# Gated linear attention group loop: PE tile placement of scores and outputs, PSUM evacuation by halves, and the place of the state updates

A Trainium2 kernel in raw Bass, reviewed for correctness before it was run.

## The reference

~~~python
import numpy as np
import jax
import jax.numpy as jnp
def _softmax(x, axis=-1):
    return jax.nn.softmax(x, axis=axis)
def _gelu(x):
    return jax.nn.gelu(x, approximate=True)
def _silu(x):
    return jax.nn.silu(x)
def _sigmoid(x):
    return jax.nn.sigmoid(x)
def _layernorm(x, axis=-1, eps=1e-05):
    m = jnp.mean(x, axis=axis, keepdims=True)
    v = jnp.var(x, axis=axis, keepdims=True)
    return (x - m) / jnp.sqrt(v + eps)
def _scatter_add(tgt, idx, src, axis=0):
    return tgt.at[idx].add(src)
def _segment_sum(src, seg, n):
    return jax.ops.segment_sum(src, seg, n)
kernel_name = 'mk_seq_preln_d1_jaxref_r4_23611e'
def setup_inputs(seed: int=0):
    np.random.seed(seed)
    _w = jnp.asarray
    def _L0_attn_setup():
        import jax, jax.numpy as jnp
        import numpy as np
        import math
        NUM_HEADS = 4
        NUM_MEM = 4
        TOPK = 2
        CAPACITY = 0.5
        GATE_NORM = 16.0
        EPS = 1e-05
        B, S, D = (4, 512, 256)
        DK, DV = (128, 256)
        HDK, HDV = (DK // NUM_HEADS, DV // NUM_HEADS)
        LOW = 16
        def _transform(x, routing_mask, sel):
            b, s0, d = x.shape
            k = sel.shape[2]
            xr = jnp.repeat(x, k, axis=1)
            s = s0 * k
            mem_flat = sel.reshape(b, -1).reshape(-1)
            batch_idx = jnp.repeat(jnp.arange(b), s)
            combined = batch_idx * NUM_MEM + mem_flat
            sorted_idx = jnp.argsort(combined)
            x_sorted = xr.reshape(b * s, d)[sorted_idx]
            counts = routing_mask.sum(1)
            offset = jnp.cumsum(counts, axis=1)
            flat_off = (offset + jnp.arange(b)[:, None] * s).reshape(-1)
            cap_len = math.ceil(s0 * CAPACITY)
            prev = jnp.concatenate([jnp.zeros((1,), flat_off.dtype), flat_off[:-1]])
            idx = jnp.arange(cap_len)[None, :] + prev[:, None]
            trunc = idx + counts.reshape(-1)[:, None] - cap_len
            mask = (trunc < flat_off[:, None]) & (trunc >= 0) & (trunc >= prev[:, None])
            trunc = jnp.where(mask, trunc, 0)
            gathered = x_sorted[trunc.reshape(-1)]
            tx = gathered.reshape(b * NUM_MEM, cap_len, d) * mask[..., None]
            tx = tx.reshape(b, NUM_MEM, cap_len, d).transpose(1, 0, 2, 3)
            return (tx, trunc, sorted_idx, mask)
        def _reconstruct(ty, trunc, sorted_idx, rw, mask, b, s0):
            M, _, cap, H, dv = ty.shape
            g = ty.transpose(1, 0, 2, 3, 4).reshape(b * M * cap, H, dv)
            g = g * mask.reshape(-1)[:, None, None]
            res = jnp.zeros((b * s0 * TOPK, H, dv), ty.dtype).at[trunc.reshape(-1)].add(g)
            inv = jnp.argsort(sorted_idx)
            out = res[inv].reshape(b, s0, TOPK, H, dv)
            return (out * rw[..., None, None]).sum(2)
        def _gla(q, k, v, gk):
            def step(Smat, inp):
                qt, kt, vt, gt = inp
                Smat = Smat * jnp.exp(gt)[..., None] + kt[..., None] * vt[..., None, :]
                o = jnp.einsum('...k,...kv->...v', qt, Smat)
                return (Smat, o)
            S0 = jnp.zeros(q.shape[1:-1] + (q.shape[-1], v.shape[-1]), q.dtype)
            _, o = jax.lax.scan(step, S0, (q, k, v, gk))
            return o
        def _forward(x, w_gate, w_q, w_k, w_v, w_gk1, w_gk2, b_gk, w_ks, w_vs, w_gk1s, w_gk2s, b_gks, w_g, w_o, norm_w):
            b, s0, d = x.shape
            scale = HDK ** (-0.5)
            probs = jax.nn.softmax(x @ w_gate, -1)
            rw, sel = jax.lax.top_k(probs, TOPK)
            rw = rw / rw.sum(-1, keepdims=True)
            routing_mask = jax.nn.one_hot(sel, NUM_MEM, dtype=jnp.int32).sum(2)
            tx, trunc, sorted_idx, mask = _transform(x, routing_mask, sel)
            cap = tx.shape[2]
            q = jnp.einsum('mbtd,dk->mbtk', tx, w_q).reshape(NUM_MEM, b, cap, NUM_HEADS, HDK) * scale
            k = jnp.einsum('mbtd,mdk->mbtk', tx, w_k).reshape(NUM_MEM, b, cap, NUM_HEADS, HDK)
            v = jnp.einsum('mbtd,mdk->mbtk', tx, w_v).reshape(NUM_MEM, b, cap, NUM_HEADS, HDV)
            gk = jnp.einsum('mbtr,mrk->mbtk', jnp.einsum('mbtd,mdr->mbtr', tx, w_gk1), w_gk2) + b_gk[:, None, None, :]
            gk = (jax.nn.log_sigmoid(gk) / GATE_NORM).reshape(NUM_MEM, b, cap, NUM_HEADS, HDK)
            to_t = lambda a: jnp.moveaxis(a, 2, 0)
            o_mem = jnp.moveaxis(_gla(to_t(q), to_t(k), to_t(v), to_t(gk)), 0, 2)
            o_rout = _reconstruct(o_mem, trunc, sorted_idx, rw, mask, b, s0)
            qs = (x @ w_q).reshape(b, s0, NUM_HEADS, HDK) * scale
            ks = (x @ w_ks).reshape(b, s0, NUM_HEADS, HDK)
            vs = (x @ w_vs).reshape(b, s0, NUM_HEADS, HDV)
            gks = (jax.nn.log_sigmoid(x @ w_gk1s @ w_gk2s + b_gks) / GATE_NORM).reshape(b, s0, NUM_HEADS, HDK)
            tt = lambda a: jnp.moveaxis(a, 1, 0)
            o_sh = jnp.moveaxis(_gla(tt(qs), tt(ks), tt(vs), tt(gks)), 0, 1)
            o = o_rout + o_sh
            g = (x @ w_g).reshape(b, s0, NUM_HEADS, HDV)
            o = o * jax.lax.rsqrt(jnp.mean(o * o, -1, keepdims=True) + EPS) * norm_w
            o = o * (g * jax.nn.sigmoid(g))
            return o.reshape(b, s0, DV) @ w_o
        key = jax.random.key(seed)
        ks = jax.random.split(key, 17)
        n = lambda i, shp: 0.02 * jax.random.normal(ks[i], shp, dtype=jnp.float32)
        return {'x': jax.random.normal(ks[0], (B, S, D), dtype=jnp.float32), 'w_gate': n(1, (D, NUM_MEM)), 'w_q': n(2, (D, DK)), 'w_k': n(3, (NUM_MEM, D, DK)), 'w_v': n(4, (NUM_MEM, D, DV)), 'w_gk1': n(5, (NUM_MEM, D, LOW)), 'w_gk2': n(6, (NUM_MEM, LOW, DK)), 'b_gk': n(7, (NUM_MEM, DK)), 'w_ks': n(8, (D, DK)), 'w_vs': n(9, (D, DV)), 'w_gk1s': n(10, (D, LOW)), 'w_gk2s': n(11, (LOW, DK)), 'b_gks': n(12, (DK,)), 'w_g': n(13, (D, DV)), 'w_o': n(14, (DV, D)), 'norm_w': jnp.ones((HDV,), dtype=jnp.float32)}
    _L0_attn_in = _L0_attn_setup()
    def _L0_ffn_setup():
        import jax, jax.numpy as jnp
        import numpy as np
        CAPACITY_FACTOR = 1.0
        key = jax.random.key(seed)
        ks = jax.random.split(key, 5)
        B, S, D, E, F = (2, 512, 256, 8, 1024)
        x = jax.random.normal(ks[0], (B, S, D), dtype=jnp.float32)
        Ws = jax.random.normal(ks[1], (D, E), dtype=jnp.float32) * (1.0 / np.sqrt(D))
        bs = jnp.zeros((E,), dtype=jnp.float32)
        W1 = jax.random.normal(ks[2], (E, D, F), dtype=jnp.float32) * (1.0 / np.sqrt(D))
        b1 = jnp.zeros((E, F), dtype=jnp.float32)
        W2 = jax.random.normal(ks[3], (E, F, D), dtype=jnp.float32) * (1.0 / np.sqrt(F))
        b2 = jnp.zeros((E, D), dtype=jnp.float32)
        return {'x': x, 'Ws': Ws, 'bs': bs, 'W1': W1, 'b1': b1, 'W2': W2, 'b2': b2}
    _L0_ffn_in = _L0_ffn_setup()
    _d = {'L0_attn_x': _L0_attn_in['x'], 'L0_attn_w_gate': _L0_attn_in['w_gate'], 'L0_attn_w_q': _L0_attn_in['w_q'], 'L0_attn_w_k': _L0_attn_in['w_k'], 'L0_attn_w_v': _L0_attn_in['w_v'], 'L0_attn_w_gk1': _L0_attn_in['w_gk1'], 'L0_attn_w_gk2': _L0_attn_in['w_gk2'], 'L0_attn_b_gk': _L0_attn_in['b_gk'], 'L0_attn_w_ks': _L0_attn_in['w_ks'], 'L0_attn_w_vs': _L0_attn_in['w_vs'], 'L0_attn_w_gk1s': _L0_attn_in['w_gk1s'], 'L0_attn_w_gk2s': _L0_attn_in['w_gk2s'], 'L0_attn_b_gks': _L0_attn_in['b_gks'], 'L0_attn_w_g': _L0_attn_in['w_g'], 'L0_attn_w_o': _L0_attn_in['w_o'], 'L0_attn_norm_w': _L0_attn_in['norm_w'], 'L0_ffn_Ws': _L0_ffn_in['Ws'], 'L0_ffn_bs': _L0_ffn_in['bs'], 'L0_ffn_W1': _L0_ffn_in['W1'], 'L0_ffn_b1': _L0_ffn_in['b1'], 'L0_ffn_W2': _L0_ffn_in['W2'], 'L0_ffn_b2': _L0_ffn_in['b2']}
    _x0 = _d['L0_attn_x']
    _d['L0_attn_x'] = jax.random.normal(jax.random.fold_in(jax.random.key(seed), 1), (8, 512, 256), dtype=_x0.dtype)
    del _x0
    return _d
def reference(L0_attn_x, L0_attn_w_gate, L0_attn_w_q, L0_attn_w_k, L0_attn_w_v, L0_attn_w_gk1, L0_attn_w_gk2, L0_attn_b_gk, L0_attn_w_ks, L0_attn_w_vs, L0_attn_w_gk1s, L0_attn_w_gk2s, L0_attn_b_gks, L0_attn_w_g, L0_attn_w_o, L0_attn_norm_w, L0_ffn_Ws, L0_ffn_bs, L0_ffn_W1, L0_ffn_b1, L0_ffn_W2, L0_ffn_b2):
    def _L0_attn_ref(x, w_gate, w_q, w_k, w_v, w_gk1, w_gk2, b_gk, w_ks, w_vs, w_gk1s, w_gk2s, b_gks, w_g, w_o, norm_w):
        import jax, jax.numpy as jnp
        import numpy as np
        import math
        NUM_HEADS = 4
        NUM_MEM = 4
        TOPK = 2
        CAPACITY = 0.5
        GATE_NORM = 16.0
        EPS = 1e-05
        B, S, D = (4, 512, 256)
        DK, DV = (128, 256)
        HDK, HDV = (DK // NUM_HEADS, DV // NUM_HEADS)
        LOW = 16
        def _transform(x, routing_mask, sel):
            b, s0, d = x.shape
            k = sel.shape[2]
            xr = jnp.repeat(x, k, axis=1)
            s = s0 * k
            mem_flat = sel.reshape(b, -1).reshape(-1)
            batch_idx = jnp.repeat(jnp.arange(b), s)
            combined = batch_idx * NUM_MEM + mem_flat
            sorted_idx = jnp.argsort(combined)
            x_sorted = xr.reshape(b * s, d)[sorted_idx]
            counts = routing_mask.sum(1)
            offset = jnp.cumsum(counts, axis=1)
            flat_off = (offset + jnp.arange(b)[:, None] * s).reshape(-1)
            cap_len = math.ceil(s0 * CAPACITY)
            prev = jnp.concatenate([jnp.zeros((1,), flat_off.dtype), flat_off[:-1]])
            idx = jnp.arange(cap_len)[None, :] + prev[:, None]
            trunc = idx + counts.reshape(-1)[:, None] - cap_len
            mask = (trunc < flat_off[:, None]) & (trunc >= 0) & (trunc >= prev[:, None])
            trunc = jnp.where(mask, trunc, 0)
            gathered = x_sorted[trunc.reshape(-1)]
            tx = gathered.reshape(b * NUM_MEM, cap_len, d) * mask[..., None]
            tx = tx.reshape(b, NUM_MEM, cap_len, d).transpose(1, 0, 2, 3)
            return (tx, trunc, sorted_idx, mask)
        def _reconstruct(ty, trunc, sorted_idx, rw, mask, b, s0):
            M, _, cap, H, dv = ty.shape
            g = ty.transpose(1, 0, 2, 3, 4).reshape(b * M * cap, H, dv)
            g = g * mask.reshape(-1)[:, None, None]
            res = jnp.zeros((b * s0 * TOPK, H, dv), ty.dtype).at[trunc.reshape(-1)].add(g)
            inv = jnp.argsort(sorted_idx)
            out = res[inv].reshape(b, s0, TOPK, H, dv)
            return (out * rw[..., None, None]).sum(2)
        def _gla(q, k, v, gk):
            def step(Smat, inp):
                qt, kt, vt, gt = inp
                Smat = Smat * jnp.exp(gt)[..., None] + kt[..., None] * vt[..., None, :]
                o = jnp.einsum('...k,...kv->...v', qt, Smat)
                return (Smat, o)
            S0 = jnp.zeros(q.shape[1:-1] + (q.shape[-1], v.shape[-1]), q.dtype)
            _, o = jax.lax.scan(step, S0, (q, k, v, gk))
            return o
        def _forward(x, w_gate, w_q, w_k, w_v, w_gk1, w_gk2, b_gk, w_ks, w_vs, w_gk1s, w_gk2s, b_gks, w_g, w_o, norm_w):
            b, s0, d = x.shape
            scale = HDK ** (-0.5)
            probs = jax.nn.softmax(x @ w_gate, -1)
            rw, sel = jax.lax.top_k(probs, TOPK)
            rw = rw / rw.sum(-1, keepdims=True)
            routing_mask = jax.nn.one_hot(sel, NUM_MEM, dtype=jnp.int32).sum(2)
            tx, trunc, sorted_idx, mask = _transform(x, routing_mask, sel)
            cap = tx.shape[2]
            q = jnp.einsum('mbtd,dk->mbtk', tx, w_q).reshape(NUM_MEM, b, cap, NUM_HEADS, HDK) * scale
            k = jnp.einsum('mbtd,mdk->mbtk', tx, w_k).reshape(NUM_MEM, b, cap, NUM_HEADS, HDK)
            v = jnp.einsum('mbtd,mdk->mbtk', tx, w_v).reshape(NUM_MEM, b, cap, NUM_HEADS, HDV)
            gk = jnp.einsum('mbtr,mrk->mbtk', jnp.einsum('mbtd,mdr->mbtr', tx, w_gk1), w_gk2) + b_gk[:, None, None, :]
            gk = (jax.nn.log_sigmoid(gk) / GATE_NORM).reshape(NUM_MEM, b, cap, NUM_HEADS, HDK)
            to_t = lambda a: jnp.moveaxis(a, 2, 0)
            o_mem = jnp.moveaxis(_gla(to_t(q), to_t(k), to_t(v), to_t(gk)), 0, 2)
            o_rout = _reconstruct(o_mem, trunc, sorted_idx, rw, mask, b, s0)
            qs = (x @ w_q).reshape(b, s0, NUM_HEADS, HDK) * scale
            ks = (x @ w_ks).reshape(b, s0, NUM_HEADS, HDK)
            vs = (x @ w_vs).reshape(b, s0, NUM_HEADS, HDV)
            gks = (jax.nn.log_sigmoid(x @ w_gk1s @ w_gk2s + b_gks) / GATE_NORM).reshape(b, s0, NUM_HEADS, HDK)
            tt = lambda a: jnp.moveaxis(a, 1, 0)
            o_sh = jnp.moveaxis(_gla(tt(qs), tt(ks), tt(vs), tt(gks)), 0, 1)
            o = o_rout + o_sh
            g = (x @ w_g).reshape(b, s0, NUM_HEADS, HDV)
            o = o * jax.lax.rsqrt(jnp.mean(o * o, -1, keepdims=True) + EPS) * norm_w
            o = o * (g * jax.nn.sigmoid(g))
            return o.reshape(b, s0, DV) @ w_o
        return _forward(x, w_gate, w_q, w_k, w_v, w_gk1, w_gk2, b_gk, w_ks, w_vs, w_gk1s, w_gk2s, b_gks, w_g, w_o, norm_w)
    def _L0_ffn_ref(x, Ws, bs, W1, b1, W2, b2):
        import jax, jax.numpy as jnp
        import numpy as np
        CAPACITY_FACTOR = 1.0
        B, S, D = x.shape
        E = Ws.shape[1]
        N = B * S
        k = int(CAPACITY_FACTOR * N / E)
        xf = x.reshape(N, D)
        route_prob = jax.nn.softmax(xf @ Ws + bs, axis=-1).T
        route_vals, routes = jax.lax.top_k(route_prob, k)
        xin = xf[routes]
        h = jax.nn.gelu(jnp.einsum('ekd,edf->ekf', xin, W1) + b1[:, None, :])
        out = jnp.einsum('ekf,efd->ekd', h, W2) + b2[:, None, :]
        out = out * route_vals[..., None]
        final = jnp.zeros((N, D), dtype=x.dtype).at[routes.reshape(-1)].add(out.reshape(-1, D))
        return final.reshape(B, S, D)
    x = L0_attn_x
    x = x + _L0_attn_ref(_layernorm(x, axis=-1), L0_attn_w_gate, L0_attn_w_q, L0_attn_w_k, L0_attn_w_v, L0_attn_w_gk1, L0_attn_w_gk2, L0_attn_b_gk, L0_attn_w_ks, L0_attn_w_vs, L0_attn_w_gk1s, L0_attn_w_gk2s, L0_attn_b_gks, L0_attn_w_g, L0_attn_w_o, L0_attn_norm_w)
    x = x + _L0_ffn_ref(_layernorm(x, axis=-1), L0_ffn_Ws, L0_ffn_bs, L0_ffn_W1, L0_ffn_b1, L0_ffn_W2, L0_ffn_b2)
    return x
_drawn_inputs = setup_inputs
def setup_inputs(seed=0):
    import zlib
    import numpy as np
    out = dict(_drawn_inputs(seed))
    spreads = {'L0_attn_norm_w': (1.0, 0.6),
     'L0_ffn_bs': (0.0, 0.1),
     'L0_ffn_b1': (0.0, 0.3),
     'L0_ffn_b2': (0.0, 0.1)}
    factors = {'L0_attn_w_gk1': 28.525,
     'L0_attn_w_gk2': 29.896,
     'L0_attn_b_gk': 200.0,
     'L0_attn_w_gk1s': 25.26,
     'L0_attn_w_gk2s': 24.391,
     'L0_attn_b_gks': 200.0}
    for name, (base, spread) in spreads.items():
        noise = np.random.default_rng([zlib.crc32(name.encode()), seed]).standard_normal(out[name].shape)
        drawn = base * np.exp(spread * noise) if base else spread * noise
        out[name] = jnp.asarray(drawn.astype(out[name].dtype))
    for name, factor in factors.items():
        out[name] = (out[name] * factor).astype(out[name].dtype)
    return out
~~~

## The kernel before

This version passed the check below.

Parts that the change does not touch are left out, as marked.

~~~python
from contextlib import ExitStack
import concourse.bass as bass
from concourse import mybir
F32 = mybir.dt.float32
BF16 = mybir.dt.bfloat16
I32 = mybir.dt.int32
ALU = mybir.AluOpType
ACT = mybir.ActivationFunctionType
AX = mybir.AxisListType
P = 128
B, S, D = 8, 512, 256
NT = B * S // P
TB = S // P
NH, HDK, HDV = 4, 32, 64
M, CAP = 4, 256
LOW = 16
NS = M + 1
SHARED = M
CH = 64
NCH = S // CH
NSH = B
NG = NSH + B * M * CAP // S
MROWS = M * CAP
GATED = 1360.0
E, F = 8, 1024
POOL_DIGITS = 12
NW = 4
KTOP = B * S // E
JT = KTOP // P
FT = F // P
GN = 16.0
EPS = 1e-5
ARENA = 16 * 1024
OUT_OF_RANGE = float(1 << 20)
def pieces(g):
    if g < NSH:
        return ((SHARED, 0, S),)
    m = 2 * ((g - NSH) % 2)
    return ((m, 0, CAP), (m + 1, CAP, S))
def routed(b):
    if b < B - 1:
        return range(max(b - 3, 0), b - 2)
    return range(b - 3 if b == B - 1 else b - 2, min(b - 1, B))
def build(nc, x, w_gate, w_q, w_k, w_v, w_gk1, w_gk2, b_gk, w_ks, w_vs, w_gk1s, w_gk2s, b_gks, w_g, w_o,
          norm_w, Ws, bs, W1, b1, W2, b2, out):
    xf = x.rearrange("b s d -> (b s) d")
    outf = out.rearrange("b s d -> (b s) d")
    x_c = [nc.dram_tensor(f"x_c{b}", (MROWS, D), F32, kind="Internal").ap() for b in range(B)]
    o_s = nc.dram_tensor("o_s", (B * S, D), F32, kind="Internal").ap()
    o_m = [nc.dram_tensor(f"o_m{b}", (MROWS, D), F32, kind="Internal").ap() for b in range(B)]
    x_p = nc.dram_tensor("x_p", (B * S, D + E), F32, kind="Internal").ap()
    with ExitStack() as ctx:
        def sb(name, shape, dt=F32):
            return ctx.enter_context(nc.sbuf_tensor(name, shape, dt))
        def sem(name):
            return ctx.enter_context(nc.semaphore(name))
        def sems(name, n):
            return [sem(f"{name}{i}") for i in range(n)]
        attn = ctx.enter_context(nc.psum_tensor("attn", [P, 4, 512], F32))
        flat = [ctx.enter_context(nc.psum_tensor(f"bank{i}", [P, 512], F32)) for i in range(4, 8)]
        bank = [attn[:, i, :] for i in range(4)] + [t[:, :] for t in flat]
        ident = sb("ident", [P, P])
        causal = sb("causal", [P, CH])
        rmask = sb("rmask", [P, S])
        after = sb("after", [P, P])
        ones = sb("ones", [P, P])
        same = sb("same", [P, P])
        below = sb("below", [P, P])
        tile_no = sb("tile_no", [P, NT * E], BF16)
        lane = sb("lane", [P, P], I32)
        zeros = sb("zeros", [P, 2048])
        ibuf = sb("ibuf", [P, B, TB, M], I32)
        lastrow = sb("lastrow", [P, B, TB, M])
        pidx = sb("pidx", [P, 1])
        ones_w = sb("ones_w", [P, NT * E])
        epst = sb("epst", [P, 1])
        wgg = sb("wgg", [P, 2, D + M])
        wo = sb("wo", [P, 2, D])
        nwb = sb("nwb", [P, D])
        wsb = sb("wsb", [P, 2, E])
        bsb = sb("bsb", [P, E])
        b1r = sb("b1r", [E * FT, P])
# ... lines 83 to 106 left out
        def carve(shape, dt=F32, of=None):
            n = 1
            for d in shape[1:]:
                n *= d
            words = n * (2 if dt == BF16 else 4) // 4
            ap = arena[:, arena_at[0]:arena_at[0] + words]
            arena_at[0] += words
# ... lines 114 to 117 left out
            if len(names) > 1:
                ap = ap.rearrange(f"p ({' '.join(names)}) -> p {' '.join(names)}",
                                  **dict(zip(names[1:], shape[2:])))
            return ap
        dv = lambda name, shape, dt=F32: carve(shape, dt)
        wq = dv("wq", [P, 2, P])
# ... lines 124 to 134 left out
        fe = dv("fe", [P, 2, NCH])
        qd = dv("qd", [P, 2, S])
        kd = dv("kd", [P, S])
        kt = dv("kt", [P, TB, P])
        vv = dv("vv", [P, 2, TB, D])
        am = dv("am", [P, NH, TB, CH])
        vst = dv("vst", [P, NCH, HDV])
        tst = dv("tst", [P, NCH, HDV])
        ob = dv("ob", [P, 2, TB, D])
        arena_at[0] = group_at
        xa = dv("xa", [P, 4, TB, D])
# ... lines 146 to 154 left out
        shift = dv("shift", [P, TB])
        hs = dv("hs", [P, TB * NH])
        hl = dv("hl", [P, TB * NH])
        hr = dv("hr", [P, TB * NH])
        on = dv("on", [P, TB, D])
        on2 = dv("on2", [P, TB, D])
# ... lines 161 to 228 left out
        d_kp = sem("d_kp"); d_kt = sem("d_kt"); d_s = sem("d_s"); d_am = sem("d_am"); d_vs = sem("d_vs")
        d_u = sem("d_u"); d_chain = sem("d_chain"); d_t = sem("d_t"); d_o = sem("d_o"); d_ob = sem("d_ob")
        d_st = sems("d_st", 2)
        x_re = sems("x_re", 2)
# ... lines 233 to 256 left out
        def _(pool):
# ... lines 258 to 275 left out
            for c in range(2):
                select(causal[CH * c:CH * c + CH, :], [[1, CH]], 0, -1)
            step(nc.gpsimd.memset(rmask[:, :], 1.0))
            step(nc.gpsimd.memset(rmask[:, :].rearrange("p (c t) -> p c t", c=NCH)[:, :, 0:1], 0.0))
# ... lines 280 to 291 left out
            for m in range(M):
                step(nc.gpsimd.memset(keyw[:, m:m + 1], float(M - m)))
            step(nc.gpsimd.memset(am[:, :, :, :], 0.0))
            assert done[0] == CONST_STEPS, done[0]
            pool.wait_ge(c_dve, 2)
# ... lines 297 to 311 left out
            for b in range(B):
                pool.wait_ge(d_st[0], 16 * (NSH // 2 + 1 + b))
                pool.wait_ge(d_st[1], 16 * (NSH // 2 + 1 + b))
                if b >= 4:
                    pool.wait_ge(f_oa, b - 3)
# ... lines 317 to 356 left out
        def _(sp):
# ... lines 358 to 366 left out
            for m in range(NS):
                sp.dma_start(wk[:, m, :, :], kp(w_ks if m == SHARED else w_k[m])).then_inc(w_in, 16)
                sp.dma_start(wv[:, m, :, :], kp(w_vs if m == SHARED else w_v[m])).then_inc(w_in, 16)
            for b in range(4, B):
                load_x(b)
# ... lines 372 to 380 left out
            def load_group(g):
                n = g - NSH
                sp.wait_ge(scat[n // 4], 16 * 4 * TB)
                if n >= 2:
                    sp.wait_ge(d_xp, 2 * (n - 2) + 2)
                else:
                    sp.wait_ge(d_v, 2 * 2)
                rows = x_c[n // 2][S * (n % 2):S * (n % 2) + S, :]
                sp.dma_start(xin[:, n % 2, :, :], rows.rearrange("(t p) d -> p t d", p=P)).then_inc(d_in[n % 2], 16)
            def store_group(g):
                sp.wait_ge(d_ob, g + 1)
                n = g - NSH
                rows = o_s[S * g:S * g + S, :] if g < NSH else o_m[n // 2][S * (n % 2):S * (n % 2) + S, :]
                sp.dma_start(rows.rearrange("(t p) d -> p t d", p=P), ob[:, g % 2, :, :]).then_inc(d_st[g % 2], 16)
            for g in range(NG + 2):
                if g >= 2:
                    store_group(g - 2)
                if NSH <= g + 2 < NG:
                    load_group(g + 2)
            def load_osh(b):
# ... lines 401 to 409 left out
            for r in range(2):
                sp.wait_ge(d_st[r], 16 * (NG // 2))
            load_osh(0)
            load_osh(1)
# ... lines 414 to 449 left out
        def _(act):
# ... lines 451 to 453 left out
            act.dma_start(wgg[:, :, D:D + M], kp(w_gate)).then_inc(wg_in, 16)
            act.dma_start(nwb[:, :].rearrange("p (h v) -> p h v", h=NH),
                          norm_w.rearrange("(a b n) -> a b n", a=1, b=1).to_broadcast([P, NH, HDV]))\
                .then_inc(wg_in, 16)
            act.dma_start(w1r[:, SHARED, :, :], kp(w_gk1s)).then_inc(wl_in, 16)
# ... lines 459 to 467 left out
            for i, n in ((0, 4), (1, 4), (2, 2)):
                nc.scalar.activation(tiles[0:LOW, 4 * i:4 * i + n, :],
                                     bank[4 + i][0:LOW, 0:P * n].rearrange("p (m n) -> p m n", m=n),
                                     ACT.Copy).then_inc(w_t, 1)
            nc.scalar.activation(bcol[:, :], bank[7][:, 0:NS], ACT.Copy).then_inc(w_t, 1)
            act.wait_ge(w_mm, 1)
            tiles = wz[:, :, :, :].rearrange("p m k n -> p (m k) n")
            for i, n in ((0, 4), (1, 4), (2, 2)):
                nc.scalar.activation(tiles[:, 4 * i:4 * i + n, :],
                                     bank[4 + i][:, 0:P * n].rearrange("p (m n) -> p m n", m=n),
                                     ACT.Copy).then_inc(w_z, 1)
            def a_copy(t, j):
                act.wait_ge(a_tp, t + 1)
                nc.scalar.activation(xT[:, t // TB, :, P * (t % TB):P * (t % TB) + P],
                                     bank[j % 2][:, 0:D].rearrange("p (k t) -> p k t", k=2),
                                     ACT.Copy).then_inc(a_xt, 1)
            def a_slot(b_std, b_tile):
                if b_std is not None:
                    act.wait_ge(a_mv, b_std * TB + TB)
                    nc.scalar.activation(lnv[:, :], mv[:, :, 1], ACT.Ln, bias=epst[:, 0:1]).then_inc(a_lnv, 1)
                    act.wait_ge(a_lnv, b_std + 1)
                    nc.scalar.activation(rstd[:, :], lnv[:, :], ACT.Exp, scale=-0.5).then_inc(a_rstd, 1)
                if b_tile is not None:
                    for j in range(TB):
                        t = b_tile * TB + j
                        if b_std is not None or j + 1 < TB:
                            a_copy(t + 1, j + 1)
                        act.wait_ge(a_g, t + 1)
                        nc.scalar.activation(eg[:, :], bank[2 + j % 2][:, 0:D], ACT.Exp, scale=-1.0)\
                            .then_inc(a_eg, 1)
                        act.wait_ge(a_eg, t + 1)
                        nc.scalar.activation(eg1[:, :], eg[:, :], ACT.Ln, bias=1.0).then_inc(a_1, 1)
                        act.wait_ge(a_1, t + 1)
                        if t >= 2:
                            act.wait_ge(a_3, t - 1)
                        nc.scalar.activation(eg2[:, j % 2, :], eg1[:, :], ACT.Exp, scale=-1.0).then_inc(a_2, 1)
            a_slot(0, None)
            a_copy(0, 0)
            for b in range(1, B):
                a_slot(b, b - 1)
            a_slot(None, B - 1)
            act.wait_ge(r_sub, 1)
            nc.scalar.activation(rt[1][:, :, :], rt[0][:, :, :], ACT.Exp).then_inc(r_exp, 1)
            def rows_in(g, k):
                n = g - NSH
                act.wait_ge(d_xp, 2 * n + k + 1)
                act.wait_ge(d_v, 2 * (g - 2) + 2)
                nc.scalar.activation(xt[:, n % 2, k, :], bank[4], ACT.Copy).then_inc(d_xt, 1)
            def values(g, h):
                act.wait_ge(d_v, 2 * g + h + 1)
                if g >= 2:
                    act.wait_ge(d_o, g - 1)
                nc.scalar.activation(vv[:, g % 2, 2 * h:2 * h + 2, :],
                                     bank[7].rearrange("p (j d) -> p j d", j=2), ACT.Copy).then_inc(d_vs, 1)
            for g in range(NG + 2):
                if g >= 2:
                    n = g - 2
                    act.wait_ge(d_o, n + 1)
                    if n >= 2:
                        act.wait_ge(d_st[n % 2], 16 * (n // 2))
                    nc.scalar.activation(ob[:, n % 2, :, :].rearrange("p j (h v) -> p h j v", h=NH),
                                         attn[:, :, 0:TB * HDV].rearrange("p h (j v) -> p h j v", j=TB),
                                         ACT.Copy).then_inc(d_ob, 1)
                if 1 <= g <= NG:
                    n = g - 1
                    act.wait_ge(d_kp, n + 1)
                    if n >= 1:
                        act.wait_ge(d_u, n)
                    nc.scalar.activation(kt[:, :, :].rearrange("p (i j) c -> p i j c", i=2),
                                         attn[:, 2:4, 256:512].rearrange("p i (j c) -> p i j c", j=2),
                                         ACT.Copy).then_inc(d_kt, 1)
                if g < NG:
                    act.wait_ge(d_y, g + 1)
                    if g >= 1:
                        act.wait_ge(d_g, g)
                    nc.scalar.activation(zln[:, :], ybuf[:, :], ACT.Abs).then_inc(d_soft, 1)
                    act.wait_ge(d_soft, 3 * g + 1)
                    nc.scalar.activation(zln[:, :], zln[:, :], ACT.Exp, scale=-1.0).then_inc(d_soft, 1)
                    act.wait_ge(d_soft, 3 * g + 2)
                    nc.scalar.activation(zln[:, :], zln[:, :], ACT.Ln, bias=1.0).then_inc(d_soft, 1)
                    values(g, 0)
                    if NSH <= g + 1 < NG:
                        rows_in(g + 1, 0)
                    values(g, 1)
                    if NSH <= g + 1 < NG:
                        rows_in(g + 1, 1)
                    act.wait_ge(d_fd, g + 1)
                    if g >= 2:
                        act.wait_ge(d_t, g - 1)
                    nc.scalar.activation(fe[:, g % 2, 0:NCH - 1], fd[:, 0:NCH - 1], ACT.Exp, scale=1.0 / GN)\
                        .then_inc(d_f, 1)
                    act.wait_ge(d_hi, g + 1)
                    nc.scalar.activation(ek[:, :], ek[:, :], ACT.Exp, scale=-1.0 / GN).then_inc(d_ek, 1)
                    nc.scalar.activation(eq[:, :], eq[:, :], ACT.Exp, scale=1.0 / GN).then_inc(d_eq, 1)
            def squares(b):
                act.wait_ge(f_oa, b + 1)
                nc.scalar.activation(osq[:, :, :], oa[:, :, :], ACT.Square).then_inc(f_sq, 1)
            def head_rstd(b):
                act.wait_ge(f_hs, b + 1)
                nc.scalar.activation(hl[:, :], hs[:, :], ACT.Ln, bias=epst[:, 0:1], scale=1.0 / HDV)\
                    .then_inc(f_hl, 1)
                act.wait_ge(f_hl, b + 1)
                nc.scalar.activation(hr[:, :], hl[:, :], ACT.Exp, scale=-0.5).then_inc(f_hr, 1)
            def row_rstd(b):
                act.wait_ge(f_mv, b * TB + TB)
# ... lines 573 to 583 left out
            def out_t(b):
                for k in range(2):
                    act.wait_ge(f_tp, 2 * b + k + 1)
                    nc.scalar.activation(ont[:, k, :], bank[k][:, :], ACT.Copy).then_inc(f_ont, 1)
            def norm_t(b):
                if b == 0:
                    for r in range(2):
                        act.wait_ge(d_st[r], 16 * (NG // 2))
                for k in range(2):
                    act.wait_ge(f_tp2, 2 * b + k + 1)
                    nc.scalar.activation(xn2t[:, k, :], bank[4 + k][:, :], ACT.Copy).then_inc(f_xt2, 1)
            for b in range(B + 3):
                if b < B:
# ... lines 597 to 609 left out
            act.wait_ge(b1_t, 1)
            nc.scalar.activation(b1c[:, :], bank[7][:, 0:E * FT], ACT.Copy).then_inc(b1_c, 1)
            act.wait_ge(b1_c, 1)
            def rows_t(e, r):
                for k in range(2):
                    act.wait_ge(e_tp, 2 * e + k + 1)
                    nc.scalar.activation(xet[:, r, k, :], bank[k][:, :], ACT.Copy).then_inc(e_xt, 1)
            def e_slot(e, r, first, last, col):
                if not first:
                    act.wait_ge(e_y, JT * (e - 1))
                for f in range(FT):
                    act.wait_ge(e_h, FT * e + f + 1)
                    nc.scalar.activation(ht[:, r, f, :], bank[2 + f % 4][:, :], ACT.Gelu_apprx_tanh,
                                         bias=b1c[:, col(f)]).then_inc(e_gl, 1)
                    if f == 3 and not last:
                        rows_t(e + 1, 1 - r)
            rows_t(0, 0)
            for e in range(E):
                e_slot(e, e % 2, e < 2, e == E - 1, lambda f: slice(e * FT + f, e * FT + f + 1))
        @block.vector
        def _(dve):
# ... lines 631 to 721 left out
            def gate_in(g):
                dve.wait_ge(d_z, g + 1)
                z = bank[4]
                if g < NSH:
                    ins = nc.vector.tensor_scalar(ybuf[:, :], z, bcol[:, SHARED:SHARED + 1], None, ALU.add)
                else:
                    m = pieces(g)[0][0]
                    ins = nc.vector.tensor_tensor(ybuf[:, :].rearrange("p (m t) -> p m t", m=2),
# ... lines 730 to 732 left out
            def masked(g):
# ... lines 734 to 736 left out
                nc.vector.copy_predicated(
                    am[:, :, :, :],
                    causal[:, :].bitcast(I32).unsqueeze(1).unsqueeze(1).to_broadcast([P, NH, TB, CH]),
                    attn[:, :, 0:TB * CH].rearrange("p h (j t) -> p h j t", j=TB)).then_inc(d_am, 1)
            def gate_log(g):
                dve.wait_ge(d_soft, 3 * g + 3)
                nc.vector.scalar_tensor_tensor(ybuf[:, :], ybuf[:, :], 0.0, zln[:, :], ALU.min, ALU.subtract)\
                    .then_inc(d_g, 1)
            def states(g):
                dve.wait_ge(d_u, g + 1)
                dve.wait_ge(d_f, g + 1)
                heads = [lo // CH for _, lo, _ in pieces(g)]
                for c in range(NCH - 1):
                    u = bank[c % 2][:, 256 + CH * (c // 2):256 + CH * (c // 2) + CH]
                    if c + 1 in heads:
                        continue
                    if c in heads:
                        chained(nc.vector.tensor_copy(vst[:, c, :], u))
                    else:
                        chained(nc.vector.scalar_tensor_tensor(vst[:, c, :], vst[:, c - 1, :],
                                                               fe[:, g % 2, c - 1:c], u, ALU.mult, ALU.add))
                if g >= 1:
                    dve.wait_ge(d_o, g)
                nc.vector.tensor_tensor(tst[:, 1:NCH, :], vst[:, 0:NCH - 1, :],
                                        fe[:, g % 2, 0:NCH - 1].unsqueeze(2).to_broadcast([P, NCH - 1, HDV]),
                                        ALU.mult).then_inc(d_t, 1)
            def decay(g):
# ... lines 764 to 766 left out
                dve.wait_ge(d_decay, 3 * g + 1)
                mid = cum_c[:, :, CH // 2 - 1:CH // 2]
                nc.vector.tensor_tensor(eq_c, cum_c, mid.to_broadcast([P, NCH, CH]), ALU.subtract).then_inc(d_decay, 1)
                dve.wait_ge(d_decay, 3 * g + 2)
                if g >= 1:
                    dve.wait_ge(d_f, g)
                nc.vector.tensor_tensor(fd[:, 0:NCH - 1].unsqueeze(2), eq_c[:, 0:NCH - 1, CH - 1:CH],
                                        cum_c[:, 1:NCH, CH // 2 - 1:CH // 2], ALU.add).then_inc(d_fd, 1)
                nc.vector.tensor_scalar(eq_c[:, :, 0:CH // 2], eq_c[:, :, 0:CH // 2], GATED, None, ALU.min)\
                    .then_inc(d_decay, 1)
                dve.wait_ge(d_decay, 3 * g + 3)
                nc.vector.tensor_scalar(ek[:, :], eq[:, :], -GATED, None, ALU.max).then_inc(d_hi, 1)
            def decayed(g):
                dve.wait_ge(d_ek, g + 1)
                dve.wait_ge(d_k, g + 1)
                if g >= 1:
                    dve.wait_ge(d_s, g)
                nc.vector.tensor_tensor(kd[:, :], bank[5], ek[:, :], ALU.mult).then_inc(d_kd, 1)
                dve.wait_ge(d_eq, g + 1)
                dve.wait_ge(d_q, g + 1)
# ... lines 787 to 827 left out
            def gated(b):
                dve.wait_ge(f_hr, b + 1)
                nc.vector.tensor_tensor(on[:, :, :].rearrange("p j (h v) -> p (j h) v", h=NH),
                                        oa[:, :, :].rearrange("p j (h v) -> p (j h) v", h=NH),
                                        hr[:, :].unsqueeze(2).to_broadcast([P, TB * NH, HDV]), ALU.mult)\
                    .then_inc(f_on, 1)
                dve.wait_ge(f_on, b + 1)
# ... lines 835 to 971 left out
            for e in range(4):
                q = slice(32 * e, 32 * e + 32)
                nc.vector.scalar_tensor_tensor(idxc[q, :, :], cidx[q, :, 32 * e + 16:32 * e + 32], float(P),
                                               cidx[q, :, 32 * e:32 * e + 16], ALU.mult, ALU.add)\
                    .then_inc(s_idxc, 1)
            for e in range(E):
# ... lines 978 to 980 left out
                for j in range(JT):
# ... lines 982 to 985 left out
                    dve.wait_ge(e_yb, n + 1)
                    if e >= 2 and j == 0:
                        dve.wait_ge(e_st, 16 * JT * (e - 1))
                    nc.vector.tensor_scalar(ye[:, r, j, :], yb[:, j, :], xe[:, e % 3, j, D + e:D + e + 1], None,
                                            ALU.mult).then_inc(e_ye, 1)
        @block.tensor
        def _(pe):
# ... lines 993 to 1027 left out
            pe.wait_ge(w_z, 3)
            def mm(out_, l, r, a=True, z=True):
                return nc.tensor.matmul(out_, l, r, start=a, stop=z, skip_group_check=True)
            def columns(g, k, lo, hi):
                return xT[:, g, k, lo:hi] if g < NSH else xt[:, (g - NSH) % 2, k, lo:hi]
            def channels(dst, w, g):
                for m, lo, hi in pieces(g):
                    for k in range(2):
                        ins = mm(dst[:, lo:hi], w(m)[:, k, :], columns(g, k, lo, hi), k == 0, k == 1)
                return ins
            def gate(g):
                if g >= NSH:
                    pe.wait_ge(d_xt, 2 * (g - NSH) + 2)
                if g >= 1:
                    pe.wait_ge(d_y, g)
                channels(bank[4], lambda m: wz[:, m, :, :], g).then_inc(d_z, 1)
            def keys(g):
                if g >= 1:
                    pe.wait_ge(d_kd, g)
                channels(bank[5], lambda m: wk[:, m, :, :], g).then_inc(d_k, 1)
            def queries(g):
                if g >= 1:
                    pe.wait_ge(d_qd, g)
                channels(bank[6], lambda m: wq[:, :, :], g).then_inc(d_q, 1)
            def values(g, h):
                if g or h:
                    pe.wait_ge(d_vs, 2 * g + h)
                for j in (2 * h, 2 * h + 1):
                    m = [p[0] for p in pieces(g) if p[1] <= P * j < p[2]][0]
                    for k in range(2):
                        ins = mm(bank[7][:, D * (j % 2):D * (j % 2) + D], columns(g, k, P * j, P * j + P),
                                 wv[:, m, k, :], k == 0, k == 1)
                ins.then_inc(d_v, 1)
            def rows_t(g, k):
                n = g - NSH
                if k == 0:
                    pe.wait_ge(d_in[n % 2], 16 * (n // 2 + 1))
                    pe.wait_ge(d_y, g)
                else:
                    pe.wait_ge(d_xt, 2 * n + 1)
                for j in range(TB):
                    ins = nc.tensor.transpose(bank[4][:, P * j:P * j + P], xin[:, n % 2, j, P * k:P * k + P],
                                              ident[:, :])
                ins.then_inc(d_xp, 1)
            def keys_t(g):
                pe.wait_ge(d_kd, g + 1)
                if g >= 1:
                    pe.wait_ge(d_ob, g)
                for j in range(TB):
                    ins = nc.tensor.transpose(bank[2 + j // 2][:, 256 + P * (j % 2):256 + P * (j % 2) + P],
                                              kd[:, P * j:P * j + P], ident[:, :])
                ins.then_inc(d_kp, 1)
            def scores(g):
                pe.wait_ge(d_qd, g + 1)
                pe.wait_ge(d_kt, g + 1)
                for j in range(TB):
                    for c in range(2):
                        for lo in (0, CH // 2):
                            s = slice(P * j + CH * c + lo, P * j + CH * c + lo + CH // 2)
                            t = slice(P * j + CH * c + lo, P * j + CH * c + CH)
                            to = slice(CH * c + lo, CH * c + lo + CH // 2)
                            for h in range(NH):
                                r = slice(HDK * h, HDK * h + HDK)
                                ins = mm(bank[h][to, CH * j + lo:CH * j + CH], kd[r, s], qd[r, g % 2, t])
                ins.then_inc(d_s, 1)
            def updates(g):
                pe.wait_ge(d_am, g + 1)
                pe.wait_ge(d_vs, 2 * g + 2)
                ends = [hi // CH - 1 for _, _, hi in pieces(g)]
                for j in range(TB):
                    for h in range(NH):
                        for c in range(2):
                            if 2 * j + c in ends:
                                continue
                            s = slice(CH * c, CH * c + CH)
                            r = slice(HDK * h, HDK * h + HDK)
                            ins = mm(bank[c][r, 256 + CH * j:256 + CH * j + CH], kt[s, j, r],
                                     vv[s, g % 2, j, HDV * h:HDV * h + HDV])
                ins.then_inc(d_u, 1)
            def outputs(g):
                pe.wait_ge(d_t, g + 1)
                heads = [lo // CH for _, lo, _ in pieces(g)]
                opened = set()
                for j in range(TB):
                    for c in range(2):
                        n = 2 * j + c
                        if n in heads:
                            continue
                        t = slice(CH * n, CH * n + CH)
                        for h in range(NH):
                            r = slice(HDK * h, HDK * h + HDK)
                            mm(bank[h][CH * c:CH * c + CH, HDV * j:HDV * j + HDV], qd[r, g % 2, t], tst[r, n, :],
                               (c, h) not in opened, False)
                            opened.add((c, h))
                for j in range(TB):
                    for i in range(NH):
                        for c in range(2):
                            h = (i + 2 * c) % NH
                            s = slice(CH * c, CH * c + CH)
                            ins = mm(bank[h][s, HDV * j:HDV * j + HDV], am[s, h, j, :],
                                     vv[s, g % 2, j, HDV * h:HDV * h + HDV], False, True)
                ins.then_inc(d_o, 1)
            def counts():
                pe.wait_ge(r_rout, 1)
                cnt = bank[0][:, 0:NT * M]
                rflat = rt[8][:, :, :].rearrange("p t m -> p (t m)")
                nc.tensor.matmul(cnt, after[:, :], rflat, start=True, stop=False, skip_group_check=True)
                r4 = rflat.rearrange("p (b j m) -> p b j m", b=B, m=M)
                c4 = cnt.rearrange("p (b j m) -> p b j m", b=B, m=M)
                for d in range(1, TB):
                    ins = nc.tensor.matmul(c4[:, :, 0:TB - d, :], ones[:, :], r4[:, :, d:TB, :], start=False,
                                           stop=(d == TB - 1), skip_group_check=True)
                ins.then_inc(r_suf, 1)
            for g in range(NG + 1):
                if g < NG:
                    gate(g)
                if g >= 1:
                    keys_t(g - 1)
                if g < NG:
                    keys(g)
                if g == 1:
                    pe.wait_ge(r_read, 1)
                if g >= 1:
                    scores(g - 1)
                if g < NG:
                    queries(g)
                if g >= 1:
                    updates(g - 1)
                if g < NG:
                    values(g, 0)
                    if g == 0:
                        counts()
                    if NSH <= g + 1 < NG:
                        rows_t(g + 1, 0)
                    values(g, 1)
                    if NSH <= g + 1 < NG:
                        rows_t(g + 1, 1)
                if g >= 1:
                    outputs(g - 1)
            pe.wait_ge(d_ob, NG)
            pe.wait_ge(w_in2, 16 * 5)
            def project(b):
                pe.wait_ge(f_on2, b + 1)
                for k in range(2):
                    if b:
                        pe.wait_ge(f_ont, 2 * b)
                    for j in range(TB):
                        ins = nc.tensor.transpose(bank[k][:, P * j:P * j + P], on2[:, j, P * k:P * k + P],
                                                  ident[:, :])
                    ins.then_inc(f_tp, 1)
                pe.wait_ge(f_ont, 2 * b + 2)
                if b:
                    pe.wait_ge(f_x1, 2 * b)
                for j in range(TB):
                    for k in range(2):
                        ins = mm(bank[2 + j // 2][:, D * (j % 2):D * (j % 2) + D], ont[:, k, P * j:P * j + P],
                                 wo[:, k, :], k == 0, k == 1)
                    if j % 2:
                        ins.then_inc(f_y, 1)
            def route(b):
                pe.wait_ge(f_xn2, b * TB + TB)
                for k in range(2):
                    for j in range(TB):
                        ins = nc.tensor.transpose(bank[4 + k][:, P * j:P * j + P],
                                                  xn2[:, b % 2, j, P * k:P * k + P], ident[:, :])
                    ins.then_inc(f_tp2, 1)
                pe.wait_ge(f_xt2, 2 * b + 2)
                if b >= 2:
                    pe.wait_ge(f_l8, b - 1)
                for j in range(TB):
                    for k in range(2):
                        ins = mm(bank[6 + b % 2][:, E * j:E * j + E], xn2t[:, k, P * j:P * j + P], wsb[:, k, :],
                                 k == 0, k == 1)
                ins.then_inc(f_l, 1)
            for b in range(B):
                for c in routed(b):
                    route(c)
                project(b)
# ... lines 1206 to 1213 left out
            with pe.Fori(0, 15) as i:
                pe.wait_ge(s_cmp, i + 1)
                mm(bank[1][:, 0:3], same[:, :], reached[:, :]).then_inc(s_cnt, 1)
            pe.wait_ge(s_incl, 2)
            pe.wait_ge(c_step, CONST_STEPS + 2)
            mm(bank[1][:, 4:6], below[:, :], incl[:, :, NT * E - 1:NT * E].rearrange("p k a -> p (k a)"))
            mm(bank[1][:, 6:7], same[:, :], incl[:, 0, NT * E - 1:NT * E]).then_inc(s_offs, 1)
            pe.wait_ge(s_place, 1)
            for h in range(2):
# ... lines 1223 to 1225 left out
            for t in range(NT):
                for g in range(2):
                    ins = mm(bank[3][:, P * g:P * g + P],
                             oha[:, 4 * g:4 * g + 4, :, t].rearrange("p e c -> p (e c)"),
                             ohb[:, 4 * g:4 * g + 4, :, t].rearrange("p e c -> p (e c)"),
                             t == 0 and g == 0, t == NT - 1)
            ins.then_inc(s_idx, 1)
            pe.wait_ge(b1_c, 1)
# ... lines 1234 to 1245 left out
            def hidden(e, r):
                pe.wait_ge(e_w[e % NW], 32 * (e // NW + 1))
                pe.wait_ge(e_xt, 2 * e + 2)
                for f in range(FT):
                    if e or f >= 4:
                        pe.wait_ge(e_gl, FT * e + f - 3)
                    for k in range(2):
                        ins = mm(bank[2 + f % 4][:, :], w1s[e % NW][:, k, P * f:P * f + P], xet[:, r, k, :],
                                 k == 0, k == 1)
                    ins.then_inc(e_h, 1)
                    if f == 3 and e + 1 < E:
                        rows_t(e + 1)
            def output(e, r):
                pe.wait_ge(e_gl, FT * e + FT)
                for j in range(JT):
# ... lines 1261 to 1263 left out
                    for f in range(FT):
                        ins = mm(bank[6 + j % 2][:, 0:D], ht[:, r, f, P * j:P * j + P], w2s[e % NW][:, f, :],
                                 f == 0, f == FT - 1)
                    ins.then_inc(e_y, 1)
# ... lines 1268 to 1273 left out
CONST_STEPS = 27
FIRST_STEPS = 4
W_IN = 1 + 2 * NS
_INS = ['x', 'w_gate', 'w_q', 'w_k', 'w_v', 'w_gk1', 'w_gk2', 'b_gk', 'w_ks', 'w_vs', 'w_gk1s', 'w_gk2s', 'b_gks',
        'w_g', 'w_o', 'norm_w']
_INS = ['L0_attn_' + n for n in _INS] + ['L0_ffn_' + n for n in ['Ws', 'bs', 'W1', 'b1', 'W2', 'b2']]
_OUTS = [((B, S, D), 'float32')]
def kernel(**inputs):
# ... lines 1282 to 1287 left out
    for name in _INS:
        a = _np.ascontiguousarray(inputs[name])
        arrays[f"in_{name}_dram"] = a
        args.append(nc.dram_tensor(f"in_{name}_dram", a.shape, _mybir.dt.from_np(a.dtype), kind="ExternalInput").ap())
    for i, (shape, dtype) in enumerate(_OUTS):
        dt = _mybir.dt.from_np(_np.dtype(dtype))
        args.append(nc.dram_tensor(f"out_{i}_dram", shape, dt, kind="ExternalOutput").ap())
    build(nc, *args)
    r = _run(nc, [arrays], core_ids=[0])
    got = tuple(r.results[0][f"out_{i}_dram"] for i in range(len(_OUTS)))
    return got[0]
~~~

## The change

The change aims to keep more of the PE array busy in the chunked attention loop. Heads 2 and 3 now put chunk half `c` of their outputs on the opposite 64 PSUM partitions, so the `am`·`vv` products cycle through all four 64×64 array tiles, and ScalarE undoes the swap while copying to `ob`. Each 64×64 score block becomes one matmul instead of two. In the groups that also transpose routed rows, `updates(g - 1)` moves behind `values(g, 0)`, so the PE has work while VectorE masks the scores.

~~~diff
--- before.py
+++ after.py
@@ -36,8 +36,11 @@
     if g < NSH:
         return ((SHARED, 0, S),)
     m = 2 * ((g - NSH) % 2)
     return ((m, 0, CAP), (m + 1, CAP, S))
+def half(c, h):
+    at = c if h < 2 else 1 - c
+    return slice(CH * at, CH * at + CH)
 def routed(b):
     if b < B - 1:
         return range(max(b - 3, 0), b - 2)
     return range(b - 3 if b == B - 1 else b - 2, min(b - 1, B))
@@ -524,11 +527,15 @@
                     n = g - 2
                     act.wait_ge(d_o, n + 1)
                     if n >= 2:
                         act.wait_ge(d_st[n % 2], 16 * (n // 2))
-                    nc.scalar.activation(ob[:, n % 2, :, :].rearrange("p j (h v) -> p h j v", h=NH),
-                                         attn[:, :, 0:TB * HDV].rearrange("p h (j v) -> p h j v", j=TB),
-                                         ACT.Copy).then_inc(d_ob, 1)
+                    rows = ob[:, n % 2, :, :].rearrange("p j (h v) -> p h j v", h=NH)
+                    heads = attn[:, :, 0:TB * HDV].rearrange("p h (j v) -> p h j v", j=TB)
+                    nc.scalar.activation(rows[:, 0:2, :, :], heads[:, 0:2, :, :], ACT.Copy)
+                    for c in range(2):
+                        ins = nc.scalar.activation(rows[CH * c:CH * c + CH, 2:4, :, :],
+                                                   heads[half(c, 2), 2:4, :, :], ACT.Copy)
+                    ins.then_inc(d_ob, 1)
                 if 1 <= g <= NG:
                     n = g - 1
                     act.wait_ge(d_kp, n + 1)
                     if n >= 1:
@@ -1081,15 +1088,12 @@
                 pe.wait_ge(d_qd, g + 1)
                 pe.wait_ge(d_kt, g + 1)
                 for j in range(TB):
                     for c in range(2):
-                        for lo in (0, CH // 2):
-                            s = slice(P * j + CH * c + lo, P * j + CH * c + lo + CH // 2)
-                            t = slice(P * j + CH * c + lo, P * j + CH * c + CH)
-                            to = slice(CH * c + lo, CH * c + lo + CH // 2)
-                            for h in range(NH):
-                                r = slice(HDK * h, HDK * h + HDK)
-                                ins = mm(bank[h][to, CH * j + lo:CH * j + CH], kd[r, s], qd[r, g % 2, t])
+                        t = slice(P * j + CH * c, P * j + CH * c + CH)
+                        for h in range(NH):
+                            r = slice(HDK * h, HDK * h + HDK)
+                            ins = mm(bank[h][CH * c:CH * c + CH, CH * j:CH * j + CH], kd[r, t], qd[r, g % 2, t])
                 ins.then_inc(d_s, 1)
             def updates(g):
                 pe.wait_ge(d_am, g + 1)
                 pe.wait_ge(d_vs, 2 * g + 2)
@@ -1115,17 +1119,16 @@
                             continue
                         t = slice(CH * n, CH * n + CH)
                         for h in range(NH):
                             r = slice(HDK * h, HDK * h + HDK)
-                            mm(bank[h][CH * c:CH * c + CH, HDV * j:HDV * j + HDV], qd[r, g % 2, t], tst[r, n, :],
+                            mm(bank[h][half(c, h), HDV * j:HDV * j + HDV], qd[r, g % 2, t], tst[r, n, :],
                                (c, h) not in opened, False)
                             opened.add((c, h))
                 for j in range(TB):
-                    for i in range(NH):
-                        for c in range(2):
-                            h = (i + 2 * c) % NH
+                    for i in range(2):
+                        for c, h in ((0, i), (1, 3 - i), (1, 1 - i), (0, 2 + i)):
                             s = slice(CH * c, CH * c + CH)
-                            ins = mm(bank[h][s, HDV * j:HDV * j + HDV], am[s, h, j, :],
+                            ins = mm(bank[h][half(c, h), HDV * j:HDV * j + HDV], am[s, h, j, :],
                                      vv[s, g % 2, j, HDV * h:HDV * h + HDV], False, True)
                 ins.then_inc(d_o, 1)
             def counts():
                 pe.wait_ge(r_rout, 1)
@@ -1150,18 +1153,20 @@
                 if g >= 1:
                     scores(g - 1)
                 if g < NG:
                     queries(g)
-                if g >= 1:
+                lead = NSH <= g + 1 < NG
+                if g >= 1 and not lead:
                     updates(g - 1)
                 if g < NG:
                     values(g, 0)
                     if g == 0:
                         counts()
-                    if NSH <= g + 1 < NG:
+                    if lead:
+                        updates(g - 1)
                         rows_t(g + 1, 0)
                     values(g, 1)
-                    if NSH <= g + 1 < NG:
+                    if lead:
                         rows_t(g + 1, 1)
                 if g >= 1:
                     outputs(g - 1)
             pe.wait_ge(d_ob, NG)
~~~

## The check

The check is the build for the chip, then a run in the instruction-level simulator with its race detector on. The run must end, and the outputs must be finite and agree with the reference within bounds. The ways it can end:

A. it passes
B. a data race: two accesses to the same memory (SBUF, PSUM or DRAM) that nothing orders, a PSUM bank conflict among them
C. a semaphore race: a wait that different increments can meet, or an increment or clear that is not ordered with a wait and can change what the wait sees
D. deadlock or hang: instructions wait on each other for ever, whether the build finds the cycle, the simulator stops, or the run times out
E. NaN or inf turns up in an output or on the way
F. wrong values: finite, but they differ from the reference by more than the check allows
G. a read of memory that was never written or still holds another tile's data, or an access out of bounds
H. the build refuses the kernel: no space, an operand or instruction that the hardware rules do not allow, or a check of the builder such as low-precision accumulation
I. the chip stops the program with an error

## The review, before the run

**Swap and evacuation.** Both output loops write `bank[h][half(c, h), ...]`. ScalarE reads `heads[half(c, 2), 2:4, :, :]` into `rows[CH * c:CH * c + CH, 2:4, :, :]`. For c=0, partitions 64–127 go to 0–63; for c=1 the reverse. Heads 0 and 1 are copied straight. All of `ob[:, n % 2]` is written, and shapes agree at [64, 2, 4, 64]. The starts 0 and 64 are legal.

**One increment for three copies.** Only the last ACTIVATE increments `d_ob`, so the count stays one per group. `store_group` (`d_ob >= g + 1`), `keys_t` (`d_ob >= g`) and `pe.wait_ge(d_ob, NG)` still match. The first two copies rely on ScalarE being strict FIFO, as the Trainium skill's PSUM page states. The PE already signals by its last matmul. Most visible ScalarE code increments per instruction, so a small doubt remains.

**Written bits.** For one head, `half(0, h)` and `half(1, h)` are disjoint. `(c, h) not in opened` therefore still gives one start per bank and 64-partition half. Chunk heads n=0 and n=4 get no inter term. Their columns were cleared by that start, so the `False` matmul overwrites them.

**Row tiles in one bank.** The intra order is (0,0), (1,3), (1,1), (0,2), then (0,1), (1,2), (1,0), (0,3). The banks are 0, 3, 1, 2, 1, 2, 0, 3. In the intra loop a given bank half is always fed by the same 64-row tile. Neighbours on one column half use different banks.

At the inter-to-intra seam, (1,1) writes bank 1 upper from rows 64–127, after inter head 1 wrote it from rows 32–63. Between them, (1,3) overlaps the array tiles of inter heads 2 and 3. Inter head 1 has 32 rows and (1,1) has 64, so the two are not in one tiling mode, the case in which the PSUM page reports a collision between row tiles. Safe.

**Moved updates.** `lead` holds for g = 7..22, with NG = 24. `values(g, 0)` needs `d_vs >= 2g`; `updates(g - 1)` already waits for the same 2g. Nothing that produces `d_am` needs `d_v` of group g, so no cycle appears. `values` uses bank 7 and `updates` uses banks 0 and 1. `vv` is indexed by parity and protected by `d_o`. `kt` reuse still waits for `d_u`. Every group still runs `updates` once.

**Scores, the least trusted place.** Indices are right: [32,64] by [32,64] into [64,64], with bank h fed only by row tile 32h. The change also fills the quarter with s in the second half of the chunk and t in the first, which the old split skipped.

`ek` and `eq` are each bounded by exp(1360/16) = e^85. The old blocks multiplied one large factor by one no greater than 1. The new quarter may multiply both, so its bound is near e^170, against the fp32 limit e^88.7.

`copy_predicated` drops these entries through `causal`, and `am` was zeroed. Final values cannot change, but inf or NaN could stand in PSUM and be read under the mask.

With the drawn scales, routed gk has a spread near 21.5 per channel and bias spread 4. A 63-step sum of softplus averages about 540. Overflow needs about 1480, because q·k contributes roughly e^-4. Over 512 routed channels and 32 chunks each, the expected number of exceedances is near 0.8, clustered in few channels. That makes overflow somewhat less likely than not. It fails only if that happens and the simulator objects to non-finite masked PSUM values.

**Uninitialised reads.** The mask now reads freshly written scores everywhere, which is better than before.

Chances: A 0.47, B 0.10, C 0.01, D 0.02, E 0.33, F 0.02, G 0.01, H 0.03, I 0.01.

Forecast: A.

## The result

The version produced NaN or inf.

~~~text
NonfiniteError: attn has 6 nonfinite elements, 0.00457763671875%
~~~

## The repair

A later version passed the same check. Against the failing version:

~~~diff
--- before.py
+++ after.py
@@ -1,10 +1,11 @@
 from contextlib import ExitStack
+from itertools import product
 import concourse.bass as bass
 from concourse import mybir
 F32 = mybir.dt.float32
 BF16 = mybir.dt.bfloat16
 I32 = mybir.dt.int32
 ALU = mybir.AluOpType
 ACT = mybir.ActivationFunctionType
 AX = mybir.AxisListType
 P = 128
@@ -1081,24 +1082,30 @@
                 if g >= 1:
                     pe.wait_ge(d_ob, g)
                 for j in range(TB):
                     ins = nc.tensor.transpose(bank[2 + j // 2][:, 256 + P * (j % 2):256 + P * (j % 2) + P],
                                               kd[:, P * j:P * j + P], ident[:, :])
                 ins.then_inc(d_kp, 1)
             def scores(g):
                 pe.wait_ge(d_qd, g + 1)
                 pe.wait_ge(d_kt, g + 1)
-                for j in range(TB):
-                    for c in range(2):
-                        t = slice(P * j + CH * c, P * j + CH * c + CH)
-                        for h in range(NH):
-                            r = slice(HDK * h, HDK * h + HDK)
-                            ins = mm(bank[h][CH * c:CH * c + CH, CH * j:CH * j + CH], kd[r, t], qd[r, g % 2, t])
+                ranges = (range(TB), range(2), range(2), range(NH))
+                if g % 2:
+                    blocks = [(j, c, lo, h) for j, h, c, lo in product(*ranges[0:1], ranges[3], *ranges[1:3])]
+                else:
+                    blocks = [(j, c, lo, h) for lo, j, c, h in product(ranges[2], *ranges[0:2], ranges[3])]
+                for j, c, lo, h in blocks:
+                    lo = lo * CH // 2
+                    s = slice(P * j + CH * c + lo, P * j + CH * c + lo + CH // 2)
+                    t = slice(P * j + CH * c + lo, P * j + CH * c + CH)
+                    to = slice(CH * c + lo, CH * c + lo + CH // 2)
+                    r = slice(HDK * h, HDK * h + HDK)
+                    ins = mm(bank[h][to, CH * j + lo:CH * j + CH], kd[r, s], qd[r, g % 2, t])
                 ins.then_inc(d_s, 1)
             def updates(g):
                 pe.wait_ge(d_am, g + 1)
                 pe.wait_ge(d_vs, 2 * g + 2)
                 ends = [hi // CH - 1 for _, _, hi in pieces(g)]
                 for j in range(TB):
                     for h in range(NH):
                         for c in range(2):
                             if 2 * j + c in ends:
~~~

## Which parts matter

Each of these was run through the same check:

- only the part of the repair at lines 2 to 2 (from `import concourse.bass as bass`) of the failing version: produced NaN or inf, as before

## Why

**Where the message points.** Six elements are 0.00457763671875 % of 131072, and 131072 is 128 × 4 × 256. Among the visible lines of the failing version, the one access of `attn` with that size is the source of `copy_predicated` in `masked`: `attn[:, :, 0:TB * CH]`. The new `ob` copies read 65536 or 32768 elements, and the `kt` copy reads 65536. So the non-finite values are scores that VectorE reads under the causal mask.

**The lines.** The failing version computes each chunk's score block whole:

`ins = mm(bank[h][CH * c:CH * c + CH, CH * j:CH * j + CH], kd[r, t], qd[r, g % 2, t])`

The earlier version split it by `lo`. With `lo = 0`, s was the first half of the chunk and t the whole chunk. With `lo = CH // 2`, both were in the second half. The quarter with s in the second half and t in the first was never computed. It lies wholly outside s ≤ t, so the mask drops it.

**The arithmetic.** `decay` subtracts the running sum of log gates at the middle of the chunk. The log gates are at most 0, so the difference is at least 0 in the first half and at most 0 in the second.

- `eq` is capped at `GATED` in the first half, and ScalarE takes exp(eq/16). The query factor there reaches at most e^(1360/16) = e^85. In the second half it is at most 1.
- `ek` is floored at `-GATED`, and ScalarE takes exp(−ek/16). The key factor is at most 1 in the first half and at most e^85 in the second.

Each block of the old split multiplies at most one large factor. The added quarter multiplies two, so its bound is e^170, while fp32 ends near e^88.7. The caps keep each factor finite but not that product. With strong enough gates over the chunk, an element overflows to inf, or to NaN if infinities of both signs are summed over the 32 channels. The PE leaves it in PSUM, `scores` increments `d_s` (the waits at the head of `masked` are among the lines left out), and by the element count the simulator stops at the read in `masked`, before the mask can drop the element.

**The repair.** The lines that cure it are those that bring back `lo`: `s = slice(P * j + CH * c + lo, P * j + CH * c + lo + CH // 2)`, `t = slice(P * j + CH * c + lo, P * j + CH * c + CH)`, `to`, and the matmul that uses them. The overflowing quarter is no longer computed. This is a cure rather than a silencing: no block multiplies two large factors, and every causal score is still computed.

The import alone failed as before. It only supplies `product` for the new loop. The two block orders chosen by `g % 2` visit the same set of blocks, so they do not bear on overflow. The earlier version passed with the split in plain j, c, lo, h order. That order together with the new output placement was not run.

The `half` swap, the three-part copy to `ob`, the new intra order and the moved `updates` are all untouched by the repair. They stand in the version that passed, so they are not the fault.

**Not settled.** The message names neither the group, chunk or head nor whether the values were inf or NaN. No run shows what the final output would have been without the stop.

## On a chip

Whether the result would be harmed is not shown. The skill's page "TensorE: Matmul & The Clock Gate" says accumulation is fp32, so the overflow would occur there too. By the code, the masked copy should leave those `am` entries at zero, and `outputs` then overwrites the same PSUM columns after its `start` matmuls. That `copy_predicated` ignores a non-finite masked source on the chip is not shown, and nothing was run there.

## The review in hindsight

The review named the cause. It called the scores "the least trusted place", found the added quarter, and worked out the bound "near e^170, against the fp32 limit e^88.7". It then forecast A, with E at 0.33.

The step that went wrong is "That makes overflow somewhat less likely than not." It rested on a rough tail estimate of 0.8 expected exceedances, which is close to an even chance, and that cannot close a suspicion whose bound is already broken. The estimate was allowed to outweigh the bound.

The condition "and the simulator objects to non-finite masked PSUM values" was also left as a discount. The check's own letter E includes a NaN or inf "on the way", so a masked operand of a real instruction was in scope.

The code had stronger evidence than statistics. `GATED = 1360.0` is 16 × 85, a cap that just fits one factor into fp32. The old `lo` split ensured that only one such factor entered each product. Removing the split removes the partner of the cap.

The line "The mask now reads freshly written scores everywhere, which is better than before" is right about unwritten memory, but the fresh write is also what put the non-finite values there.

The checks of the swap, the `ob` copies, the intra order and the moved `updates` were right: the passing version keeps all of them.

## What to carry to other kernels

When a change replaces a triangular or split block by a full one, bound every product in the newly computed part, even if a mask drops it later. A clamp that keeps each exponential factor finite does not keep the product of two finite. A masked read is still a read here: by the element count in its message, the simulator stopped on non-finite source elements of a predicated copy. If the worst-case bound exceeds fp32, do not acquit the code on a near-even estimate of what the data will do.
